# A change to a kernel

A Trainium2 kernel in raw Bass. Each change is traced through the code before it is run; then its result is given, and at the end why.

## The inputs

From the reference program:

~~~python
kernel_name = 'mk_gnn_preln_d2_gnn_r16_a24de4'
~~~

The reference program's inputs, by name, type and shape:

~~~text
x: float32 [6250, 256]
src: int32 [100000]
dst: int32 [100000]
L0_gnn_W0_self: float32 [256, 256]
L0_gnn_W0_neigh: float32 [256, 256]
L0_gnn_b0: float32 [256]
L0_gnn_W1_self: float32 [256, 256]
L0_gnn_W1_neigh: float32 [256, 256]
L0_gnn_b1: float32 [256]
L0_gnn_W2_self: float32 [256, 256]
L0_gnn_W2_neigh: float32 [256, 256]
L0_gnn_b2: float32 [256]
L1_gnn_Wq: float32 [256, 256]
L1_gnn_bq: float32 [256]
L1_gnn_Wk: float32 [256, 256]
L1_gnn_bk: float32 [256]
L1_gnn_Wv: float32 [256, 256]
L1_gnn_bv: float32 [256]
L1_gnn_Wo: float32 [256, 256]
L1_gnn_bo: float32 [256]
L1_gnn_W1: float32 [256, 512]
L1_gnn_b1: float32 [512]
L1_gnn_W2: float32 [512, 256]
L1_gnn_b2: float32 [256]
L1_gnn_bn1_g: float32 [256]
L1_gnn_bn1_b: float32 [256]
L1_gnn_bn2_g: float32 [256]
L1_gnn_bn2_b: float32 [256]
~~~

## The kernel

This version passes the check below. Parts that the changes do not touch are left out, as marked.

~~~python
from contextlib import ExitStack
import concourse.bass as bass
from concourse import mybir
P = 128
ALU = mybir.AluOpType
ACT = mybir.ActivationFunctionType
AX = mybir.AxisListType
F32 = mybir.dt.float32
BF16 = mybir.dt.bfloat16
I32 = mybir.dt.int32
I16 = mybir.dt.int16
BIG = 1.0e30
EPS = 1e-5
SLOPE = 0.2
HEADS = 8
BJ = 4
BE = P * BJ
SLOTS = 7
AHEAD = 4
BB = 14
SPLITS = 3
SPAN = 5
RAW = SLOTS
LATE = 4
def gnn_kernel(nc, x, src, dst, sage_w, sage_b, Wq, bq, Wk, bk, Wv, bv, Wo, bo, W1, b1, W2, b2,
               bn1_g, bn1_b, bn2_g, bn2_b, out):
    N, D = x.shape
    E = src.shape[0]
    DF = W1.shape[1]
    C = D // HEADS
    KD, KF = D // P, DF // P
    NT = -(-N // P)
    NP = NT * P
    NL = N - (NT - 1) * P
    NB = -(-E // BE)
    EP = NB * BE
    VS = D + HEADS
    RW = D + 2 * HEADS
    BATCH = BB * BE
    KS = NB // BB
    R = BB * HEADS
# ... lines 42 to 44 left out
    LOADS_BEHIND, STORES_BEHIND = 2, 3
    COLS = NB * BJ
    BT = 4
    BN = BT * P
    BATCHES = NT // BT
# ... lines 50 to 56 stand in the diff
    tables = [dram(f"h_table{i}", (NP, D)) for i in range(3)]
    early_tables = [None] + [dram(f"h_early{i}", (NP, D)) for i in range(1, 3)]
    x1_dram = dram("x1_dram", (P, NT, D))
    hln_dram = dram("hln_dram", (NT + LOADS_BEHIND, P, D))
    vs_table = dram("vs_table", (NP, VS))
    hc_dram = dram("hc_dram", (P, NT + STORES_BEHIND, KD * P))
# ... lines 63 to 70 stand in the diff
        def ps(name, shape):
            return ctx.enter_context(nc.psum_tensor(name, shape, F32))
        def sem(name):
            return ctx.enter_context(nc.semaphore(name))
        hN_words, ring_words = NT * D, SLOTS * BJ * VS
        o_se = 32256
        arena_words = 46252
        arena = sb("arena", [P, arena_words])
        h_nodes = arena[:, 0:hN_words].rearrange("p (t d) -> p t d", d=D)
        o_ring = hN_words
        ring = arena[:, o_ring:o_ring + ring_words].rearrange("p (s w) -> p s w", w=VS)
# ... lines 82 to 88 left out
        def place(words):
            of = arena[:, at_word[0]:at_word[0] + words]
# ... lines 91 to 160 left out
        NI = NB + SLOTS
# ... lines 162 to 166 left out
        HB = NB // 2
        o_raw = o_se + 6 * NI + 3 * BE
        raw_i = arena[0:HB, o_raw:o_raw + 4 * BE].bitcast(I32).rearrange("p (k h e) -> p k h e", k=2, h=2)
        raw_f = arena[0:HB, o_raw + 4 * BE:o_raw + 8 * BE].rearrange("p (k h e) -> p k h e", k=2, h=2)
        o_keep = o_raw + 8 * BE
        raw_ends = arena[0:HB, o_keep:o_keep + 8].bitcast(I32).rearrange("p (h c) -> p h c", h=2)
# ... lines 173 to 184 left out
        pads = arena[0:1, o_se + 4 * NI:o_se + 4 * NI + 3 * BE].bitcast(I32).rearrange("a (i e) -> a i e", e=BE)
# ... lines 186 to 191 left out
        bn6 = sb("bn6", [P, KD, NT + STORES_BEHIND, 6])
        raw6 = bn6[:, 1, 0:RAW * BJ, :]
        raw_words = bn6[:, 1, RAW * BJ:NT + STORES_BEHIND, :].rearrange("p t s -> p (t s)")
        raw_mv = raw_words[:, 0:2 * RAW * BJ].rearrange("p (m c) -> p m c", c=2)
        raw_scale, raw_shift = (raw_words[:, (2 + i) * RAW * BJ:(3 + i) * RAW * BJ] for i in range(2))
        bn2 = sb("bn2", [P, NT, 2])
        s_rest = bn6[:].rearrange("p f t s -> p (f t s)")[:, 0:NT * HEADS].rearrange("p (t h) -> p t h", h=HEADS)
        rstd = sb("rstd", [P, NT])
        shift = sb("shift", [P, NT])
# ... lines 201 to 204 left out
        col_of, at = {}, 0
        for name, v, k in (("bo", bo, KD), ("g1", bn1_g, KD), ("b1n", bn1_b, KD), ("g2", bn2_g, KD),
                           ("b2n", bn2_b, KD), ("b2", b2, KD), ("b1", b1, KF)):
            col_of[name] = (at, k, v)
            at += k
        def col(name, k):
# ... lines 211 to 217 stand in the diff
        marks_out = sem("marks_out")
        pads_made = sem("pads_made")
        passed = sem("passed")
        consts_made = sem("consts_made")
        ident_made = sem("ident_made")
# ... lines 223 to 239 left out
        def by_partition(table):
            return table.rearrange("(p t) d -> p t d", t=NT)
# ... lines 242 to 250 left out
        for i, (w, b) in enumerate(((Wq, bq), (Wk, bk), (Wv, bv))):
            setup_dmas.append((w_qkv[:, :, i * D:(i + 1) * D], w.rearrange("(k p) n -> p k n", p=P)))
            setup_dmas.append((b_qkv[:, i * D:(i + 1) * D], b.rearrange("(a d) -> a d", a=1).broadcast_to([P, D])))
        for name, (at, k, v) in col_of.items():
            for i in range(k):
# ... lines 256 to 287 stand in the diff
                act.dma_start(by_partition(early_tables[l])[:, NT - 1, :], zeros[:].bitcast(F32)).then_inc(const_in, 16)
            for to, of in late_dmas:
                act.dma_start(to, of).then_inc(const_in, 16)
        def setup_gpsimd(pool):
            pool.memset(pads[:, 0, :], NP).then_inc(pads_made, 1)
            pool.memset(pads[:, 1, :], -1).then_inc(pads_made, 1)
            pool.memset(pads[:, 2, :], 0).then_inc(pads_made, 1)
# ... lines 295 to 300 left out
            pool.memset(ring[:, :, D:D + 1], 1.0).then_inc(consts_made, 1)
            pool.memset(ones_c, 1.0).then_inc(consts_made, 1)
            pool.iota(starts_c, [[0, 1]], 0, P, allow_small_or_imprecise_dtypes=True).then_inc(consts_made, 1)
            pool.iota(blocks_c, [[1, NI]], -SLOTS, 0, allow_small_or_imprecise_dtypes=True).then_inc(consts_made, 1)
            pool.iota(batch_first[:], [[BB, KS + 1]], 0, 0, allow_small_or_imprecise_dtypes=True).then_inc(consts_made, 1)
        NCONST = 11
        def setup_vector(dve):
            dve.wait_ge(consts_made, NCONST)
# ... lines 309 to 315 stand in the diff
                ins.then_inc(walk_made, 1)
                dve.wait_ge(walk_made, step[0])
            link(dve.tensor_copy(raw_f, raw_i))
            link(dve.tensor_scalar(node_tile, raw_i[:, 1], 7, None, ALU.logical_shift_right))
            link(dve.tensor_scalar(raw_f[:, 1], raw_f[:, 1], float(NT), None, ALU.mult))
            link(dve.scalar_tensor_tensor(raw_f[:, 1], node_tile, float(1 - P * NT), raw_f[:, 1], ALU.mult, ALU.add))
            for k, to in ((0, dst_e[:]), (1, src_e[:, 0:COLS])):
                dve.wait_ge(walk_turned, k + 1)
                for h in range(2):
                    link(dve.tensor_copy(to[:, h * HB * BJ:(h + 1) * HB * BJ].rearrange("p (b j) -> p j b", j=BJ),
                                         banks[:, 2 * k + h, 0:HB * BJ].rearrange("p (j b) -> p j b", j=BJ)))
            assert step[0] == EDGES_TURNED
            dve.wait_ge(walk_turned, 3)
            link(dve.tensor_scalar(cmp_c[0:TC, 0:NB], banks[0:TC, 7, 0:NB], starts_c[0:TC], None, ALU.is_lt))
            link(dve.tensor_reduce(count_c[0:TC], cmp_c[0:TC, 0:NB], AX.X, ALU.add))
            link(dve.tensor_scalar(count_c[0:TC], count_c[0:TC], -1.0, 0.0, ALU.add, ALU.max))
            link(dve.tensor_scalar(cmp_c[0:NT], blocks_c[0:NT], count_c[0:NT], None, ALU.is_ge))
            dve.wait_ge(walk_turned, 5)
            link(dve.tensor_copy(row_f, banks[0:1, 6, 0:TC]))
            link(dve.scalar_tensor_tensor(tile_span[:], row_f[0:1, 1:TC], float(NB), row_f[0:1, 0:NT], ALU.mult, ALU.add))
            dve.wait_ge(walk_turned, 6)
            link(dve.tensor_tensor(need_f, banks[0:1, 5, 0:NI], blocks_c[0:1], ALU.add))
            link(dve.tensor_scalar(need_f, need_f, float(BJ), float(BJ), ALU.mult, ALU.add))
            assert step[0] == WALKED - 1
            dve.tensor_scalar(need[:], need_f, float(BJ), None, ALU.max).then_inc(walk_made, 1)
        EDGES_TURNED = 8
        WALKED = EDGES_TURNED + 9
        def batch_tables_vector(dve):
# ... lines 344 to 366 left out
            link(dve.tensor_tensor(left, one, joined, ALU.mult))
            link(dve.memset(left[:, 0:NB:BB], 0.0))
            link(dve.memset(right, 0.0))
            link(dve.tensor_tensor(right[:, 0:NB - 1], one[:, 0:NB - 1], joined[:, 1:NB], ALU.mult))
            link(dve.memset(right[:, BB - 1:NB:BB], 0.0))
            link(dve.tensor_scalar(run_marks[:], run_marks[:], -1.0, BIG, ALU.add, ALU.mult))
            link(dve.memset(batch_f[:, 0:2], 0.0))
            link(dve.tensor_scalar(batch_f[:, 2:KS + 2], banks[0:1, 5, SLOTS + BB - 1:NI:BB], -1.0, None, ALU.add))
# ... lines 375 to 377 left out
            def per_batch(a):
                return a.rearrange("a (k t) -> a k t", t=1).broadcast_to([1, KS + 1, NT])
            b_from, b_to = per_tile(row_f[0:1, 0:NT]), per_tile(row_f[0:1, 1:NT + 1])
            lo, hi = (unit_f[0:1, i] for i in range(2))
# ... lines 382 to 388 stand in the diff
            link(dve.tensor_tensor(keep_w[:, :, BE], raw_i[:, 0, :, BE - 1], raw_ends[:, :, 3], ALU.is_equal))
            link(dve.tensor_scalar(keep_w, keep_w, -1.0, BIG, ALU.add, ALU.mult))
            for h in range(2):
                link(dve.tensor_scalar(raw_16[:, h, :], raw_f[:, 0, h, :], raw_f[:, 0, h, 0:1], None, ALU.subtract))
            assert step[0] == TABLES
        TABLES = 34
        def batch_tables_scalar(act):
            act.wait_ge(tables_made, TABLES)
            for h in range(2):
                act.dma_start(keep_dram[h * HB * HEADS:(h + 1) * HB * HEADS, :].rearrange("(b q) e -> b q e", q=HEADS),
                              keep_w[:, h, :].rearrange("b (o e) -> b o e", o=1).broadcast_to([HB, HEADS, BE + 2])).then_inc(marks_out, 16)
                act.dma_start(dst16_dram[:, h * HB * BE:(h + 1) * HB * BE].rearrange("a (b e) -> (a b) e", e=BE),
                              raw_16[:, h, :]).then_inc(marks_out, 16)
        def walk_tables_tensor(pe):
# ... lines 403 to 405 left out
            for k in range(2):
                pe.wait_ge(walk_made, (1, 4)[k])
                for h in range(2):
                    for j in range(BJ):
                        last = pe.transpose(banks[:, 2 * k + h, j * HB:(j + 1) * HB], raw_f[:, k, h, j:BE:BJ], ident[0:HB, 0:HB])
                last.then_inc(walk_turned, 1)
            pe.wait_ge(walk_made, EDGES_TURNED)
            pe.matmul(banks[0:TC, 7, 0:NB], ones_row[0:1, 0:TC], dst_e[0:1, 0:COLS:BJ], start=True, stop=True).then_inc(walk_turned, 1)
            pe.matmul(banks[0:1, 4, 0:NB], ident[:, P - 1:P], dst_e[:, BJ - 1:COLS:BJ], start=True, stop=True).then_inc(walk_turned, 1)
            pe.wait_ge(walk_made, EDGES_TURNED + 3)
# ... lines 416 to 422 stand in the diff
        ln_var = sem("ln_var")
        ln_sqrt = sem("ln_sqrt")
        ln_fold = sem("ln_fold")
        ln_done = sem("ln_done")
        pad_zero = sem("pad_zero")
        stored0 = sem("stored0")
        x_tiles = x[0:(NT - 1) * P, :].rearrange("(t p) d -> p t d", p=P)
        def load_x(sp, g):
            t0, t1 = ln_groups[g]
            t1 = min(t1, NT - 1)
            sp.dma_start(h_nodes[:, t0:t1, :], x_tiles[:, t0:t1, :]).then_inc(ln_in[g], 16)
        def norm_x_sync(sp):
            for g in range(1, len(ln_groups)):
# ... lines 436 to 478 stand in the diff
                apart(pool)
                for j in range(BJ):
# ... lines 481 to 523 stand in the diff
        last_stored = [sem(f"last_stored{l}") for l in range(2)]
        LAST_STORES = 16 * (NT // GS + 2)
        LATE_STEPS = LATE + 2
        def late_ends_vector(dve):
            step = [0]
# ... lines 529 to 536 left out
            link(dve.tensor_scalar(late_ids, iota_n[:], float(NT), float(NT - 1), ALU.mult, ALU.add))
# ... lines 538 to 562 left out
        def late_rows_vector(dve, l):
            for b in range(LATE):
                dve.wait_ge(landed[b], since("landed", l, 16 * BJ))
                dve.wait_ge(late_found, l * LATE + b + 1)
                for i in range(2):
                    rows = ring[:, b * BJ + 2 * i:b * BJ + 2 * i + 2, 0:D]
# ... lines 569 to 574 left out
        W = {n: sem(n) for n in TOTAL if n != "landed"}
        landed = [sem(f"landed{s}") for s in range(SLOTS)]
# ... lines 577 to 586 left out
        def gathers(pool, w, width, may_fill):
            def rounds(i2):
                for half in range(2):
                    pool.wait_ge(idx_in[half], i2 * 16 + (w * HALF + 1) * 16)
                    for n in range(RAW if w == 0 and half == 0 and isinstance(i2, int) else 0, BB):
# ... lines 592 to 595 left out
                        for j in range(BJ):
                            pool.indirect_dma_start(ring[:, s * BJ + j, 0:width], None, table,
                                                    bass.IndirectOffsetOnAxis(idx_v[:, half, n * BJ + j:n * BJ + j + 1], 0)
                                                    ).then_inc(landed[s], 16)
# ... lines 600 to 602 left out
        def relay(sp, w):
            if w == 0:
                for half in range(2):
                    load_indices(sp, half, half)
                sp.sem_inc(W["slots_free"], SLOTS)
# ... lines 608 to 610 left out
            def ready(i, s):
                sp.wait_ge(landed[s], since("landed", w, (i + 1) * (16 * BJ)))
                if isinstance(i, int) and i == 0:
                    if w == 0:
                        sp.wait_ge(ln_done, NT + (s + 1) * BJ)
# ... lines 616 to 643 left out
        def base_and_span(dve, w, t):
            b0, b1 = span(dve, t)
            if w > 0 or not isinstance(t, int) or t > 0:
                dve.wait_ge(W["onehot_made"], since("onehot_made", w, (b0 + t) * BJ))
            dve.tensor_scalar(iota_t[:], iota_n[:], tile_base[:, bass.ds(t, 1)], None, ALU.add).then_inc(W["base_moved"], 1)
            return b0, b1
        def onehots(dve, w, t, b0, b1, behind_first=None):
            dve.wait_ge(W["base_moved"], since("base_moved", min(w, 3), t + 1))
            apart(dve)
            def of_block(b):
                for j in range(BJ):
                    dve.wait_ge(W["onehot_used"], since("onehot_used", w, (b + t) * BJ + j + 1))
                    dve.tensor_scalar(onehot[:, j, :], iota_t[:], dst_e[:, bass.ds(b * BJ + j, 1)], None,
                                      ALU.is_equal).then_inc(W["onehot_made"], 1)
            if behind_first is None:
                with dve.Fori(b0, b1 + 1) as b:
                    of_block(b)
            else:
                of_block(b0)
                behind_first()
                with dve.If(b0 < b1):
                    with dve.Fori(b0 + 1, b1 + 1) as b:
                        of_block(b)
        def sage_gpsimd(pool, l):
            if l == 0:
                raw_rows_gpsimd(pool)
                pool.wait_ge(stored0, 16 * len(ln_groups))
            else:
                pool.wait_ge(const_in, CONSTS)
# ... lines 673 to 675 left out
            def may_fill(i, s):
                if l > 0 and isinstance(i, int) and i == 0 and s == LATE:
                    pool.wait_ge(last_stored[l - 1], LAST_STORES)
                pool.wait_ge(W["slots_free"], since("slots_free", l, i * SLOTS + s + 1))
# ... lines 680 to 682 left out
        def sage_tensor(pe, l):
            if l == 0:
                walk_tables_tensor(pe)
                pe.wait_ge(walk_made, WALKED)
                pe.wait_ge(const_in, FIRST_CONSTS)
                pe.sem_inc(W["onehot_used"], BJ)
            else:
                pe.wait_ge(const_in, CONSTS)
                late_rows_tensor(pe, l)
            idle_ps = banks[:, 3 if l < 2 else 7, :]
            def sums(t):
                b0, b1 = span(pe, t)
# ... lines 695 to 745 left out
        def sage_vector(dve, l):
            def means(t):
# ... lines 748 to 750 left out
                dve.reciprocal(small[:, 1:2], small[:, 0:1]).then_inc(W["deg"], 1)
                dve.wait_ge(W["deg"], since("deg", l, 2 * t + 2))
                wait(dve, W["turned"], since("turned", l, t))
                dve.tensor_scalar(mean[:], agg[:, 0:D], small[:, 1:2], None, ALU.mult).then_inc(W["mean_made"], 1)
            def residual(t):
                dve.wait_ge(x_in, 16 * t + 16)
                dve.wait_ge(W["out_done"], since("out_done", l, t + 1))
                dve.tensor_tensor(h_nodes[:, t, :], dense[:, 0:D], x_tile[:], ALU.add).then_inc(W["h_made"], 1)
                dve.wait_ge(W["h_made"], since("h_made", l, t + 1))
                apart(dve)
                dve.bn_stats(stats6, h_nodes[:, t, :]).then_inc(x1_stats, 1)
                dve.wait_ge(x1_stats, 2 * t + 1)
                apart(dve)
                dve.bn_aggr(mean_var, stats6).then_inc(x1_stats, 1)
                dve.wait_ge(x1_stats, 2 * t + 2)
                dve.tensor_scalar(var_eps, mean_var[:, 1:2], EPS, None, ALU.add).then_inc(Q["var"], 1)
            def step(t):
                onehots(dve, l, t, *base_and_span(dve, l, t))
                means(t)
            def last_layer_step(t):
# ... lines 771 to 775 left out
                if there(t):
                    onehots(dve, l, t, *base_and_span(dve, l, t), behind_first=between)
                    means(t)
                else:
# ... lines 780 to 795 stand in the diff
                batch_tables_vector(dve)
                with dve.Fori(GS, 2 * GS) as t:
                    step(t)
                late_ends_vector(dve)
# ... lines 800 to 807 left out
        def sage_scalar(act, l):
            to = by_partition(tables[l + 1]) if l < 2 else x1_dram
            early = by_partition(early_tables[l + 1]) if l < 2 else None
            def own_rows(t):
                wait(act, W["turned"], since("turned", l, t))
                act.activation(h_self[:], h_nodes[:, t, :], ACT.Copy).then_inc(W["self_made"], 1)
# ... lines 814 to 817 left out
            def store(t, n=1):
                act.wait_ge(W["h_made"], since("h_made", l, t + n))
                if l == 2:
                    act.dma_start(to[:, bass.ds(t, n), :], h_nodes[:, bass.ds(t, n), :]).then_inc(W["stored"], 16)
                    return
                if not isinstance(t, int) or t < NT - 1:
                    act.dma_start(early[:, bass.ds(t, n), :], h_nodes[:, bass.ds(t, n), :]).then_inc(W["stored"], 16)
                act.dma_start(to[:, bass.ds(t, n), :], h_nodes[:, bass.ds(t, n), :]).then_inc(last_stored[l], 16)
            def step(t):
# ... lines 827 to 830 left out
                act.activation(h_nodes[:, t, :], dense[:, 0:D], ACT.Relu).then_inc(W["h_made"], 1)
# ... lines 832 to 837 left out
            def root_of(t):
                act.wait_ge(Q["var"], t + 1)
                act.activation(root, var_eps, ACT.Sqrt).then_inc(Q["sqrt"], 1)
# ... lines 841 to 875 left out
        Q = {n: sem(f"q_{n}") for n in ("var", "sqrt", "fold", "h_made", "turned", "lhs_made", "out_done",
                                        "taken", "step", "s_made", "hln_out", "vs_out")}
        stats6, mean_var, var_eps, root, scale1, shift1 = (
            small[:, a:b] for a, b in ((40, 46), (46, 48), (48, 49), (49, 50), (50, 51), (51, 52)))
        def norm_fold_vector(dve, t):
# ... lines 881 to 883 left out
            dve.reciprocal(scale1, root).then_inc(Q["fold"], 1)
            dve.wait_ge(Q["fold"], 2 * t + 1)
            dve.scalar_tensor_tensor(shift1, mean_var[:, 0:1], -1.0, scale1, ALU.mult, ALU.mult).then_inc(Q["fold"], 1)
            dve.wait_ge(Q["fold"], 2 * t + 2)
            apart(dve)
        def norm_scalar(act, t):
            wait(act, Q["turned"], t)
            wait(act, Q["hln_out"], 16 * t)
            act.wait_ge(Q["fold"], 2 * t + 2)
            apart(act)
            act.activation(hln, h_nodes[:, t, :], ACT.Relu, bias=shift1, scale=scale1).then_inc(Q["h_made"], 1)
# ... lines 895 to 915 left out
        def values_out_scalar(act, t):
            act.wait_ge(Q["taken"], t + 1)
            act.wait_ge(Q["s_made"], t + 1)
            act.dma_start(by_partition(vs_table)[:, bass.ds(t, 1), :], vs_tile.rearrange("p (o d) -> p o d", o=1)).then_inc(Q["vs_out"], 16)
        def project_vector(dve, t):
# ... lines 921 to 925 left out
            dve.tensor_tensor(qk[:, 0:D], qk[:, 0:D], qk[:, D:2 * D], ALU.mult).then_inc(Q["step"], 1)
# ... lines 927 to 930 left out
            dve.tensor_scalar(s_node[:, t, :], small[:, 8:8 + HEADS], float(C) ** -0.5, None, ALU.mult).then_inc(Q["step"], 1)
# ... lines 932 to 982 left out
        def attend_gpsimd(pool):
# ... lines 984 to 986 left out
            with pool.Fori(0, KS // 2) as k2:
                for half in range(2):
                    pool.wait_ge(cols_for[half], k2 * 16 + 16)
                    for s in range(BB):
                        pool.wait_ge(G["slot_free"], k2 * (2 * BB) + (half * BB + s + 1))
                        apart(pool)
                        for j in range(BJ):
                            at = (half * BB + s) * BJ + j
                            pool.indirect_dma_start(v_ring[:, at, 0:VS], None, vs_table,
                                                    bass.IndirectOffsetOnAxis(idx_v[:, half, s * BJ + j:s * BJ + j + 1], 0)
                                                    ).then_inc(landed_v[half * 2 + s // SLOTS], 16)
# ... lines 998 to 1048 left out
        def attend_tensor(pe):
# ... lines 1050 to 1053 left out
            def scores(k, c, half):
                s0, s1 = CHUNKS[c]
                for s in range(s0, s1):
                    for g in range(BJ):
                        at = (s - s0) * BE + g * P
# ... lines 1059 to 1153 left out
            def weigh(k):
                t0, t1 = tiles_of_batch(pe, k)
# ... lines 1156 to 1164 left out
                _, b1 = unit(pe, k, t0)
# ... lines 1166 to 1172 left out
                with pe.If(t1 > t0):
                    with pe.Fori(t0 + 1, t1 + 1) as t:
                        b0, b1 = unit(pe, k, t)
# ... lines 1176 to 1196 left out
        def attend_scalar(act):
# ... lines 1198 to 1214 left out
            def scores_in(k):
                for half in range(2):
                    act.wait_ge(landed_v[k % 2 * 2 + half], ROUND_DMAS * (k // 2 + 1))
                    blocks = slice(half * SLOTS, (half + 1) * SLOTS)
# ... lines 1219 to 1221 left out
            def softmax(k):
# ... lines 1223 to 1241 left out
                to = batch_slots(k).rearrange("p (s j) w -> p j s w", j=BJ)
# ... lines 1243 to 1268 left out
            def weigh(k):
                t0, t1 = tiles_of_batch(act, k)
# ... lines 1271 to 1302 left out
        def attend_vector(dve):
# ... lines 1304 to 1429 left out
            def attention(t, k):
# ... lines 1431 to 1447 left out
                dve.tensor_tensor(heads(mean[:]), heads(x_tile[:]), spread(den), ALU.mult).then_inc(G["attn_made"], 1)
            def out_stats(t, rows):
                dve.wait_ge(G["h_made"], (t + 1) * KD)
                apart(dve)
                for f in range(KD):
                    dve.bn_stats(bn6[:, f, bass.ds(t, 1), :].rearrange("p t s -> p (t s)"), rows[f]).then_inc(G["h_stats"], 1)
            def weighted(b, slot, s):
                v = v_ring[:, bass.ds(slot * BJ, BJ), 0:D].rearrange("p j (h c) -> p j h c", h=HEADS)
                w = back_w[:, :, bass.ds(s * HEADS, HEADS)].rearrange("p j (h o) -> p j h o", o=1)
                dve.tensor_tensor(v, v, w.broadcast_to([P, BJ, HEADS, C]), ALU.mult).then_inc(G["rows_ready"], 1)
# ... lines 1458 to 1462 left out
            def weigh(k, t0, t1):
# ... lines 1464 to 1467 left out
                def pairs(t, b0, b1):
# ... lines 1469 to 1472 left out
                _, b1 = unit(dve, k, t0)
                pairs(t0, k * BB, b1)
                with dve.If(t1 > t0):
                    with dve.Fori(t0 + 1, t1 + 1) as t:
                        b0, b1 = unit(dve, k, t)
# ... lines 1478 to 1489 left out
        F = {n: sem(f"f_{n}") for n in ("step", "var", "root", "hb_made", "f1_done", "f1_taken", "z_done", "z_made",
                                        "stats2", "x1_in", "zs_made", "turned", "o_made", "o_out")}
        var, scale, bias = (small[:, 40 + 2 * i:42 + 2 * i] for i in range(3))
        FOLD_STEPS = KD + 4
        def fold_norm(dve, w, gname, bname):
            n = w * FOLD_STEPS
            first, count = ((STORES_BEHIND, NT), (0, BATCHES + 1))[w]
            mv = small[:, 32:36].rearrange("p (f c) -> p f c", f=KD)
            g, b = (cols[:, col_of[name][0]:col_of[name][0] + KD] for name in (gname, bname))
            for f in range(KD):
                dve.bn_aggr(mv[:, f, :], bn6[:, f, first:first + count, :].rearrange("p t s -> p (t s)")).then_inc(F["step"], 1)
            n += KD
            dve.wait_ge(F["step"], n)
            dve.tensor_scalar(var, mv[:, :, 1], EPS, None, ALU.add).then_inc(F["var"], 1)
            dve.wait_ge(F["root"], w + 1)
# ... lines 1505 to 1511 left out
        def roots(act, w):
            act.wait_ge(F["var"], w + 1)
            act.activation(var, var, ACT.Sqrt).then_inc(F["root"], 1)
# ... lines 1515 to 1522 left out
        def feed_forward_vector(dve):
# ... lines 1524 to 1527 left out
            def norm(i):
                for f in range(KD):
                    dve.tensor_scalar(batch(i, f), batch(i, f), scale[:, f:f + 1], bias[:, f:f + 1], ALU.mult, ALU.add).then_inc(F["hb_made"], 1)
# ... lines 1531 to 1533 left out
            def residual(i):
# ... lines 1535 to 1542 left out
                for f in range(KD):
                    rows = h_cols[:, NT - 1, f, 0:NL] if isinstance(i, int) and i == BATCHES else batch(i, f)
                    dve.bn_stats(bn6[:, f, slot, :].rearrange("p t s -> p (t s)"), rows).then_inc(F["stats2"], 1)
# ... lines 1546 to 1553 left out
            for g, (t0, t1) in enumerate(out_groups):
                dve.wait_ge(F["turned"], g + 1)
                x1_g = x1_late[:, t0:t1, :].rearrange("p t d -> p (t d)")
                dve.tensor_tensor(x1_g, x1_g, turned_bank(g)[:, 0:(t1 - t0) * D], ALU.add).then_inc(F["o_made"], 1)
# ... lines 1558 to 1560 left out
        def feed_forward_tensor(pe):
# ... lines 1562 to 1592 left out
            for g, (t0, t1) in enumerate(out_groups):
# ... lines 1594 to 1598 left out
                for t in range(t0, t1):
                    for f in range(KD):
                        at = (t - t0) * D + f * P
                        last = pe.transpose(turned_bank(g)[:, at:at + P], h_cols[:, t, f, :], ident[:])
                last.then_inc(F["turned"], 1)
        def feed_forward_scalar(act):
            roots(act, 0)
            def take(i, half):
                for m in range(KF):
# ... lines 1608 to 1610 left out
                    act.activation(f1[:, half, m, 0:nodes_of(i)], banks[:, m, 0:nodes_of(i)], ACT.Relu,
                                   bias=col("b1", m)).then_inc(F["f1_taken"], 1)
# ... lines 1613 to 1619 left out
            for t0, t1 in out_groups:
                for f in range(KD):
                    of = h_cols[:, t0:t1, f, :]
                    act.activation(of, of, ACT.Identity, bias=bias[:, f:f + 1], scale=scale[:, f:f + 1]).then_inc(F["zs_made"], 1)
        def feed_forward_sync(sp):
            sp.wait_ge(G["dst_made"], KS)
            for to, of in ((w_1, W1), (w_2, W2)):
                sp.dma_start(to, of.rearrange("(k p) n -> p k n", p=P)).then_inc(late_in, 16)
            sp.wait_ge(G["a_used"], pairs_of(sp, NB - BB - 1 + SLOTS))
# ... lines 1629 to 1639 left out
            for g, (t0, t1) in enumerate(out_groups):
                sp.wait_ge(F["o_made"], g + 1)
                t1 = min(t1, NT - 1)
                sp.dma_start(out_t[:, t0:t1, :], x1_late[:, t0:t1, :]).then_inc(F["o_out"], 16)
# ... lines 1644 to 1646 left out
        def _(sp):
            setup_sync(sp)
            sp.wait_ge(walk_made, WALKED)
            for l in range(3):
                sage_sync(sp, l)
            attend_sync(sp)
# ... lines 1653 to 1661 stand in the diff
                sage_scalar(act, l)
            attend_scalar(act)
            feed_forward_scalar(act)
        @block.vector
# ... lines 1666 to 1672 stand in the diff
            feed_forward_vector(dve)
        @block.tensor
        def _(pe):
            for l in range(3):
                sage_tensor(pe, l)
# ... lines 1678 to 1680 left out
        def _(pool):
# ... lines 1682 to 1685 left out
_INS = ["x", "src", "dst"] + [f"L0_gnn_{n}" for i in range(3) for n in (f"W{i}_self", f"W{i}_neigh", f"b{i}")] + [
# ... lines 1687 to 1706 left out
~~~

## The check

Each version is built for the chip and then run in the instruction-level simulator with its race detector on. The run must end, and the outputs must be finite and agree with the reference within bounds. A version can fail by a data race, a semaphore race, a deadlock, NaN or inf, wrong values, a read of memory that it has not written, or a refusal by the build. The simulator fills memory that was never written with NaN and refuses most reads of bytes that still belong to an earlier tile.

## Change 1, to the kernel above

~~~diff
--- before.py
+++ after.py
@@ -50,7 +50,7 @@
     GO = 7
     GS = 8
     ROUNDS = NB // SLOTS
-    assert NB % SLOTS == 0 and NB % (2 * BB) == 0 and KD == 2 and R <= P and BB == 2 * SLOTS
+    assert E % BE and E // BE == NB - 1 and NB % SLOTS == 0 and NB % (2 * BB) == 0 and KD == 2 and R <= P and BB == 2 * SLOTS
     assert NT % GS == 1 and NT % GO == 0 and BATCHES % 2 == 0 and NT - BATCHES * BT == 1
     def dram(name, shape, dt=F32):
         return nc.dram_tensor(name, shape, dt, kind="Internal").ap()
@@ -63,8 +63,6 @@
     s_dram = dram("s_dram", (2 * NP + P, DW), BF16)
     keep_dram = dram("keep_dram", (NB * HEADS, BE + 2), BF16)
     dst16_dram = dram("dst16_dram", (1, EP), I16)
-    dst_ext = dram("dst_ext", (1, EP + BE), I32)
-    src_ext = dram("src_ext", (1, EP), I32)
     with ExitStack() as ctx:
         def sb(name, shape, dt=F32):
             return ctx.enter_context(nc.sbuf_tensor(name, shape, dt))
@@ -211,7 +209,6 @@
             return cols[:, col_of[name][0] + k:col_of[name][0] + k + 1]
         const_in = sem("const_in")
         raw_in = sem("raw_in")
-        ext_in = sem("ext_in")
         edges_in = sem("edges_in")
         ends_in = sem("ends_in")
         tables_made = sem("tables_made")
@@ -256,32 +253,32 @@
                 setup_dmas.append((cols[:, at + i:at + i + 1], v[i * P:(i + 1) * P].rearrange("(p a) -> p a", a=1)))
         first_dmas, late_dmas = setup_dmas[0:3], setup_dmas[3:]
         FIRST_CONSTS, CONSTS = 16 * len(first_dmas), 16 * (len(setup_dmas) + 2)
+        EDGE_DMAS, END_DMAS = 8, 8
         def setup_sync(sp):
             sp.dma_start(raw_idx[:].rearrange("p (b j) -> p b j", j=BJ),
                          src[0:RAW * BE].rearrange("(b p j) -> p b j", p=P, j=BJ)).then_inc(raw_in, 16)
             load_x(sp, 0)
-            sp.dma_start(dst_ext[0:1, 1:1 + E].rearrange("a (r c) -> (a r) c", r=32),
-                         dst.rearrange("(r c) -> r c", r=32)).then_inc(ext_in, 16)
-            sp.dma_start(src_ext[0:1, 0:E].rearrange("a (r c) -> (a r) c", r=32),
-                         src.rearrange("(r c) -> r c", r=32)).then_inc(ext_in, 16)
             sp.wait_ge(pads_made, 3)
-            sp.dma_start(dst_ext[0:1, 0:1], pads[:, 1, 0:1]).then_inc(ext_in, 16)
-            sp.dma_start(dst_ext[0:1, 1 + EP:BE + EP], pads[:, 1, 0:BE - 1]).then_inc(ext_in, 16)
-            sp.dma_start(dst_ext[0:1, 1 + E:1 + EP], pads[:, 0, 0:EP - E]).then_inc(ext_in, 16)
-            sp.dma_start(src_ext[0:1, E:EP], pads[:, 2, 0:EP - E]).then_inc(ext_in, 16)
+            whole, rest = E // BE, E % BE
+            for k, of in ((0, dst), (1, src)):
+                rows = of[0:whole * BE].rearrange("(b e) -> b e", e=BE)
+                sp.dma_start(raw_i[:, k, 0, :], rows[0:HB]).then_inc(edges_in, 16)
+                sp.dma_start(raw_i[0:HB - 1, k, 1, :], rows[HB:NB - 1]).then_inc(edges_in, 16)
+                sp.dma_start(raw_i[HB - 1:HB, k, 1, 0:rest], of[whole * BE:E].rearrange("(a e) -> a e", a=1)).then_inc(edges_in, 16)
+                sp.dma_start(raw_i[HB - 1:HB, k, 1, rest:BE], pads[:, 2 * k, rest:BE]).then_inc(edges_in, 16)
             norm_x_sync(sp)
-            sp.wait_ge(ext_in, 16 * 6)
-            for k, of in ((0, dst_ext[0:1, 1:1 + EP]), (1, src_ext[0:1, :])):
-                for h in range(2):
-                    sp.dma_start(raw_i[:, k, h, :],
-                                 of[:, h * HB * BE:(h + 1) * HB * BE].rearrange("a (b e) -> (a b) e", e=BE)).then_inc(edges_in, 16)
-            for c, of in ((0, dst_ext[0:1, 0:EP]), (1, dst_ext[0:1, BE:BE + EP])):
-                for h in range(2):
-                    blocks = of[:, h * HB * BE:(h + 1) * HB * BE].rearrange("a (b e) -> (a b) e", e=BE)
-                    sp.dma_start(raw_ends[:, h, 2 * c:2 * c + 2], blocks[:, 0:2]).then_inc(ends_in, 16)
-        def setup_scalar(act):
             for to, of in first_dmas:
-                act.dma_start(to, of).then_inc(const_in, 16)
+                sp.dma_start(to, of).then_inc(const_in, 16)
+            pairs = dst[BE - 1:BE - 1 + (NB - 2) * BE].rearrange("(b e) -> b e", e=BE)[:, 0:2]
+            last_pair = dst[(NB - 1) * BE - 1:(NB - 1) * BE + 1].rearrange("(a e) -> a e", a=1)
+            sp.dma_start(raw_ends[0:1, 0, 0:1], pads[:, 1, 0:1]).then_inc(ends_in, 16)
+            sp.dma_start(raw_ends[1:HB, 0, 0:2], pairs[0:HB - 1]).then_inc(ends_in, 16)
+            sp.dma_start(raw_ends[0:HB - 1, 1, 0:2], pairs[HB - 1:NB - 2]).then_inc(ends_in, 16)
+            sp.dma_start(raw_ends[HB - 1:HB, 1, 0:2], last_pair).then_inc(ends_in, 16)
+            sp.dma_start(raw_ends[:, 0, 2:4], pairs[0:HB]).then_inc(ends_in, 16)
+            sp.dma_start(raw_ends[0:HB - 2, 1, 2:4], pairs[HB:NB - 2]).then_inc(ends_in, 16)
+            sp.dma_start(raw_ends[HB - 2:HB - 1, 1, 2:4], last_pair).then_inc(ends_in, 16)
+            sp.dma_start(raw_ends[HB - 1:HB, 1, 3:4], pads[:, 1, 0:1]).then_inc(ends_in, 16)
         def late_setup_scalar(act):
             act.wait_ge(consts_made, NCONST)
             for l in range(1, 3):
@@ -309,7 +306,7 @@
             dve.tensor_scalar(ident[:], iota_n[:], part[:, 0:1], None, ALU.is_equal).then_inc(ident_made, 1)
         def walk_tables_vector(dve):
             TC = NT + 1
-            dve.wait_ge(edges_in, 64)
+            dve.wait_ge(edges_in, 16 * EDGE_DMAS)
             step = [0]
             def link(ins):
                 step[0] += 1
@@ -382,7 +379,7 @@
             link(dve.tensor_tensor(lo, b_from, per_batch(batch_first[:]), ALU.max))
             link(dve.scalar_tensor_tensor(hi, per_batch(batch_first[:]), float(BB - 1), b_to, ALU.add, ALU.min))
             link(dve.scalar_tensor_tensor(unit_table[:].rearrange("a (k t) -> a k t", t=NT), hi, 256.0, lo, ALU.mult, ALU.add))
-            dve.wait_ge(ends_in, 64)
+            dve.wait_ge(ends_in, 16 * END_DMAS)
             link(dve.memset(keep_w, 0.0))
             link(dve.tensor_tensor(keep_w[:, :, 0], raw_i[:, 0, :, 0], raw_ends[:, :, 0], ALU.is_equal))
             link(dve.tensor_tensor(keep_w[:, :, 1:BE], raw_i[:, 0, :, 1:BE], raw_i[:, 0, :, 0:BE - 1], ALU.is_equal))
@@ -416,7 +413,7 @@
             pe.matmul(banks[0:1, 6, 0:TC], count_c[0:TC], ident[0:TC, 0:TC], start=True, stop=True).then_inc(walk_turned, 1)
             pe.wait_ge(walk_made, EDGES_TURNED + 4)
             pe.matmul(banks[0:1, 5, 0:NI], ones_c[0:NT], cmp_c[0:NT], start=True, stop=True).then_inc(walk_turned, 1)
-        ln_groups = [(0, 4), (4, 13), (13, 25), (25, 37), (37, NT)]
+        ln_groups = [(0, 4), (4, 13), (13, 25), (25, 37), (37, 45), (45, NT)]
         ln_in = [sem(f"ln_in{g}") for g in range(len(ln_groups))]
         ln_stats = sem("ln_stats")
         ln_aggr = sem("ln_aggr")
@@ -436,43 +433,102 @@
                 load_x(sp, g)
             sp.wait_ge(pad_zero, 1)
             sp.dma_start(h_nodes[0:NL, NT - 1, :], x[(NT - 1) * P:N, :]).then_inc(ln_in[-1], 16)
+        raw_groups = [(0, 1)] + [(b, min(b + 2, RAW)) for b in range(1, RAW, 2)]
+        norm_order = [("x", 0), ("x", 1), ("x", 2), ("x", 3), ("r", 0), ("r", 1), ("x", 4), ("x", 5), ("r", 2), ("r", 3)]
+        assert len(norm_order) == len(ln_groups) + len(raw_groups)
+        def norm_group(kind, g):
+            if kind == "x":
+                t0, t1 = ln_groups[g]
+                return (t1 - t0, [h_nodes[:, t, :] for t in range(t0, t1)], bn6[:, 0, t0:t1, :], bn2[:, t0:t1, :],
+                        rstd[:, t0:t1], shift[:, t0:t1])
+            m0, m1 = (b * BJ for b in raw_groups[g])
+            return m1 - m0, [ring[:, m, 0:D] for m in range(m0, m1)], raw6[:, m0:m1, :], raw_mv[:, m0:m1, :], raw_scale[:, m0:m1], raw_shift[:, m0:m1]
+        def norm_place(kind, g):
+            at = norm_order.index((kind, g))
+            return at, sum(norm_group(*of)[0] for of in norm_order[0:at + 1])
+        def norm_stats_vector(dve, kind, g):
+            n, rows, six, mv, scale, _ = norm_group(kind, g)
+            _, upto = norm_place(kind, g)
+            if kind == "x":
+                dve.wait_ge(ln_in[g], 32 if ln_groups[g][1] == NT else 16)
+            for i in range(n):
+                if kind == "r" and i % BJ == 0:
+                    dve.wait_ge(landed[raw_groups[g][0] + i // BJ], 16 * BJ)
+                dve.bn_stats(six[:, i, :], rows[i]).then_inc(ln_stats, 1)
+            dve.wait_ge(ln_stats, upto)
+            for i in range(n):
+                dve.bn_aggr(mv[:, i, :], six[:, i, :]).then_inc(ln_aggr, 1)
+            dve.wait_ge(ln_aggr, upto)
+            dve.tensor_scalar(scale, mv[:, :, 1], EPS, None, ALU.add).then_inc(ln_var, 1)
+        def norm_fold_rows_vector(dve, kind, g):
+            _, _, _, mv, scale, moved = norm_group(kind, g)
+            at, _ = norm_place(kind, g)
+            dve.wait_ge(ln_sqrt, at + 1)
+            dve.reciprocal(scale, scale).then_inc(ln_fold, 1)
+            dve.wait_ge(ln_fold, 2 * at + 1)
+            dve.scalar_tensor_tensor(moved, mv[:, :, 0], -1.0, scale, ALU.mult, ALU.mult).then_inc(ln_fold, 1)
         def norm_x_vector(dve):
             dve.memset(h_nodes[:, NT - 1, :], 0.0).then_inc(pad_zero, 1)
-            def fold(g):
-                t0, t1 = ln_groups[g]
-                dve.wait_ge(ln_sqrt, g + 1)
-                dve.reciprocal(rstd[:, t0:t1], rstd[:, t0:t1]).then_inc(ln_fold, 1)
-                dve.wait_ge(ln_fold, 2 * g + 1)
-                dve.scalar_tensor_tensor(shift[:, t0:t1], bn2[:, t0:t1, 0], -1.0, rstd[:, t0:t1],
-                                         ALU.mult, ALU.mult).then_inc(ln_fold, 1)
-            for g, (t0, t1) in enumerate(ln_groups):
-                dve.wait_ge(ln_in[g], 32 if t1 == NT else 16)
-                for t in range(t0, t1):
-                    dve.bn_stats(bn6[:, 0, t, :], h_nodes[:, t, :]).then_inc(ln_stats, 1)
-                dve.wait_ge(ln_stats, t1)
-                for t in range(t0, t1):
-                    dve.bn_aggr(bn2[:, t, :], bn6[:, 0, t, :]).then_inc(ln_aggr, 1)
-                dve.wait_ge(ln_aggr, t1)
-                dve.tensor_scalar(rstd[:, t0:t1], bn2[:, t0:t1, 1], EPS, None, ALU.add).then_inc(ln_var, 1)
-                if g:
-                    fold(g - 1)
-            fold(len(ln_groups) - 1)
-        def norm_x_scalar(act):
-            rows = by_partition(tables[0])
-            for g in range(len(ln_groups) + 1):
-                if g < len(ln_groups):
+            norm_stats_vector(dve, "x", 0)
+            norm_fold_rows_vector(dve, "x", 0)
+            walk_tables_vector(dve)
+            norm_stats_vector(dve, "x", 1)
+            norm_stats_vector(dve, "x", 2)
+            norm_fold_rows_vector(dve, "x", 1)
+            norm_stats_vector(dve, "x", 3)
+            norm_fold_rows_vector(dve, "x", 2)
+            norm_stats_vector(dve, "r", 0)
+            norm_fold_rows_vector(dve, "x", 3)
+            norm_stats_vector(dve, "r", 1)
+            norm_fold_rows_vector(dve, "r", 0)
+            norm_stats_vector(dve, "x", 4)
+            norm_fold_rows_vector(dve, "r", 1)
+            norm_stats_vector(dve, "x", 5)
+            norm_fold_rows_vector(dve, "x", 4)
+            norm_fold_rows_vector(dve, "x", 5)
+        def norm_ring_vector(dve):
+            norm_stats_vector(dve, "r", 2)
+            norm_stats_vector(dve, "r", 3)
+            norm_fold_rows_vector(dve, "r", 2)
+            norm_fold_rows_vector(dve, "r", 3)
+        def norm_rows_scalar(act):
+            rows_out = by_partition(tables[0])
+            def root(kind, g):
+                at, _ = norm_place(kind, g)
+                scale = norm_group(kind, g)[4]
+                act.wait_ge(ln_var, at + 1)
+                act.activation(scale, scale, ACT.Sqrt).then_inc(ln_sqrt, 1)
+            def norm(kind, g):
+                n, rows, _, _, scale, moved = norm_group(kind, g)
+                at, _ = norm_place(kind, g)
+                act.wait_ge(ln_fold, 2 * at + 2)
+                for i in range(n):
+                    act.activation(rows[i], rows[i], ACT.Relu, bias=moved[:, i:i + 1], scale=scale[:, i:i + 1]).then_inc(ln_done, 1)
+                if kind == "x":
                     t0, t1 = ln_groups[g]
-                    act.wait_ge(ln_var, g + 1)
-                    act.activation(rstd[:, t0:t1], rstd[:, t0:t1], ACT.Sqrt).then_inc(ln_sqrt, 1)
-                if g:
-                    t0, t1 = ln_groups[g - 1]
-                    act.wait_ge(ln_fold, 2 * g)
-                    for t in range(t0, t1):
-                        act.activation(h_nodes[:, t, :], h_nodes[:, t, :], ACT.Relu, bias=shift[:, t:t + 1],
-                                       scale=rstd[:, t:t + 1]).then_inc(ln_done, 1)
                     act.wait_ge(ln_done, t1)
-                    act.dma_start(rows[:, t0:t1, :], h_nodes[:, t0:t1, :]).then_inc(stored0, 16)
-        raw_groups = [(0, 1)] + [(b, min(b + 2, RAW)) for b in range(1, RAW, 2)]
+                    act.dma_start(rows_out[:, t0:t1, :], h_nodes[:, t0:t1, :]).then_inc(stored0, 16)
+            root("x", 0)
+            norm("x", 0)
+            root("x", 1)
+            root("x", 2)
+            norm("x", 1)
+            root("x", 3)
+            norm("x", 2)
+            root("r", 0)
+            norm("x", 3)
+            root("r", 1)
+            root("x", 4)
+            root("x", 5)
+            norm("x", 4)
+            norm("x", 5)
+            norm("r", 0)
+            norm("r", 1)
+            root("r", 2)
+            root("r", 3)
+            norm("r", 2)
+            norm("r", 3)
+            act.wait_ge(stored0, 16 * len(ln_groups))
         def raw_rows_gpsimd(pool):
             pool.wait_ge(raw_in, 16)
             for s in range(RAW):
@@ -481,43 +537,6 @@
                     pool.indirect_dma_start(ring[:, s * BJ + j, 0:D], None, x,
                                             bass.IndirectOffsetOnAxis(raw_idx[:, s * BJ + j:s * BJ + j + 1], 0)
                                             ).then_inc(landed[s], 16)
-        def raw_stats_vector(dve, g):
-            b0, b1 = raw_groups[g]
-            m0, m1 = b0 * BJ, b1 * BJ
-            for b in range(b0, b1):
-                dve.wait_ge(landed[b], 16 * BJ)
-                for m in range(b * BJ, b * BJ + BJ):
-                    dve.bn_stats(raw6[:, m, :], ring[:, m, 0:D]).then_inc(ln_stats, 1)
-            dve.wait_ge(ln_stats, NT + m1)
-            for m in range(m0, m1):
-                dve.bn_aggr(raw_mv[:, m, :], raw6[:, m, :]).then_inc(ln_aggr, 1)
-            dve.wait_ge(ln_aggr, NT + m1)
-            dve.tensor_scalar(raw_scale[:, m0:m1], raw_mv[:, m0:m1, 1], EPS, None, ALU.add).then_inc(ln_var, 1)
-        def raw_fold_vector(dve, g):
-            m0, m1 = (b * BJ for b in raw_groups[g])
-            dve.wait_ge(ln_sqrt, len(ln_groups) + g + 1)
-            dve.reciprocal(raw_scale[:, m0:m1], raw_scale[:, m0:m1]).then_inc(ln_fold, 1)
-            dve.wait_ge(ln_fold, 2 * (len(ln_groups) + g) + 1)
-            dve.scalar_tensor_tensor(raw_shift[:, m0:m1], raw_mv[:, m0:m1, 0], -1.0, raw_scale[:, m0:m1],
-                                     ALU.mult, ALU.mult).then_inc(ln_fold, 1)
-        def raw_rows_scalar(act):
-            def root(g):
-                m0, m1 = (b * BJ for b in raw_groups[g])
-                act.wait_ge(ln_var, len(ln_groups) + g + 1)
-                act.activation(raw_scale[:, m0:m1], raw_scale[:, m0:m1], ACT.Sqrt).then_inc(ln_sqrt, 1)
-            def norm(g):
-                m0, m1 = (b * BJ for b in raw_groups[g])
-                act.wait_ge(ln_fold, 2 * (len(ln_groups) + g) + 2)
-                for m in range(m0, m1):
-                    act.activation(ring[:, m, 0:D], ring[:, m, 0:D], ACT.Relu, bias=raw_shift[:, m:m + 1],
-                                   scale=raw_scale[:, m:m + 1]).then_inc(ln_done, 1)
-            root(0)
-            norm(0)
-            for g in range(1, len(raw_groups)):
-                root(g)
-                if g > 1:
-                    norm(g - 1)
-            norm(len(raw_groups) - 1)
         late_ends_made = sem("late_ends_made")
         late_found = sem("late_found")
         late_added = sem("late_added")
@@ -780,16 +799,8 @@
                     between()
                 if there(t - 5):
                     project_vector(dve, t - 5)
-            def raw_rows():
-                for g in range(1, len(raw_groups)):
-                    raw_stats_vector(dve, g)
-                    if g > 1:
-                        raw_fold_vector(dve, g - 1)
-                raw_fold_vector(dve, len(raw_groups) - 1)
             if l == 0:
-                raw_stats_vector(dve, 0)
-                raw_fold_vector(dve, 0)
-                onehots(dve, 0, 0, *base_and_span(dve, 0, 0), behind_first=raw_rows)
+                onehots(dve, 0, 0, *base_and_span(dve, 0, 0), behind_first=lambda: norm_ring_vector(dve))
                 means(0)
                 with dve.Fori(1, GS) as t:
                     step(t)
@@ -1653,9 +1664,7 @@
             feed_forward_sync(sp)
         @block.scalar
         def _(act):
-            norm_x_scalar(act)
-            setup_scalar(act)
-            raw_rows_scalar(act)
+            norm_rows_scalar(act)
             sage_scalar(act, 0)
             batch_tables_scalar(act)
             for l in range(1, 3):
@@ -1666,7 +1675,6 @@
         def _(dve):
             setup_vector(dve)
             norm_x_vector(dve)
-            walk_tables_vector(dve)
             for l in range(3):
                 sage_vector(dve, l)
             attend_vector(dve)
~~~

### Trace

1. The hunks, in order.
   - Assert: adds `E % BE and E // BE == NB - 1`.
   - DRAM: drops `dst_ext`, `src_ext`.
   - Semaphores: drops `ext_in`.
   - `setup_sync`: fills `raw_i` (8 DMAs, `edges_in`) and `raw_ends` (8 DMAs, `ends_in`) straight from `dst`, `src`, `pads`. It also takes over `first_dmas` (`const_in`).
   - Vector waits: `edges_in` and `ends_in` go from 64 to 128.
   - `ln_groups`: five groups become six, so `ln_in` has six semaphores.
   - Norm helpers: rewritten around `norm_order`, over `bn6`, `bn2`, `rstd`, `shift`, `raw6`, `raw_mv`, `raw_scale`, `raw_shift`, and the `ln_*` semaphores.
   - Old raw helpers: removed. In `sage_vector`, `behind_first` is now `norm_ring_vector`.
   - Scalar and Vector programs: `norm_rows_scalar` alone; `walk_tables_vector` sits inside `norm_x_vector`.

2. Sizes. `NT % 8 == 1`, `NT % 7 == 0` and `NT - 4*BATCHES == 1` with even `BATCHES` fit NT=49, used below. NB is a multiple of 28: NB=196, HB=98. E is 100000 by the printed shape of `src` and BE is 512, so the new assert on E can be computed: 160 edges are left over, and 195 is NB - 1. Its first part only demands a partly filled last block, and `NB = -(-E // BE)` then gives `E // BE == NB - 1` automatically. The old code DMAed `pads[:, 0, 0:EP - E]`, which would have been empty for a whole multiple, so the assert is consistent.

3. Is every word of `raw_i` written with the same data? For h=0, rows 0..97 come from `rows[0:HB]`. For h=1, partitions 0..96 come from `rows[HB:NB - 1]`, 97 rows. Partition 97 takes `of[whole*BE:E]` in columns 0:rest and `pads[:, 2 * k, rest:BE]` in the remainder. k=0 picks pad 0 (NP) and k=1 picks pad 2 (zero), as before. Destinations are disjoint and shapes match. `sp.wait_ge(pads_made, 3)` precedes the pad reads. Eight DMAs times 16 is 128, all needed by `dve.wait_ge(edges_in, 16 * EDGE_DMAS)`, so no partial count can satisfy it.

4. `raw_ends`: block b formerly had columns 0:2 = dst[b*BE-1], dst[b*BE], and columns 2:4 = dst[(b+1)*BE-1], dst[(b+1)*BE]. `pairs[i]` is dst[(i+1)*BE-1], dst[(i+1)*BE], for i up to NB-3.
   - Columns 0:2: block 1 gets pairs[0]; block HB gets pairs[HB-1]; block NB-2 gets pairs[NB-3]; block NB-1 gets `last_pair`.
   - Columns 2:4: block 0 gets pairs[0]; block HB gets pairs[HB]; block NB-3 gets pairs[NB-3]; block NB-2 gets `last_pair`; column 3 of block NB-1 gets -1.
   The end of the `pairs` slice is (NB-1)*BE-1, below E. `last_pair` ends at (NB-1)*BE+1, which is at most E because the remainder is nonzero.

5. Two words stay unwritten: column 1 of block 0 and column 2 of block NB-1. Are they read? The printed consumers take `raw_ends[:, :, 0]` and `raw_ends[:, :, 3]` only. Both columns are complete. This closes on the `keep_w` lines; eight DMAs give the 128 of `ends_in`.

6. Could `pads` be overwritten before the two late -1 DMAs read it? They are covered by `ends_in`, not `edges_in`, while Vector writes walk and batch tables earlier. `pads` occupies `o_se + 4*NI` for 3*BE words, and `o_raw = o_se + 6*NI + 3*BE` leaves space for six NI strips beside it. `raw_i`, `raw_f` and `raw_ends` lie above. The definitions of `unit_f`, `one`, `left` and the others are left out; no printed line places one on `pads`. This stays a residual risk.

7. Counts of the norm stages. `raw_groups` is (0,1),(1,3),(3,5),(5,7), so 6+4=10 matches `norm_order`. Group row counts in that order are 4,9,12,12,4,8,8,4,8,8, with running totals 4,13,25,37,41,49,57,61,69,77. Vector issues stats x0,x1,x2,x3,r0,r1,x4,x5, then r2,r3: the same order. Each `ln_stats` and `ln_aggr` wait therefore demands every increment issued so far. Folds go x0,x1,x2,x3,r0,r1,x4,x5,r2,r3; `2 * at + 1` is exact each time.

8. Scalar roots go x0,x1,x2,x3,r0,r1,x4,x5,r2,r3, so `ln_sqrt` also follows `at`. Norms go x0..x5, then r0..r3. For x, `ln_done` reaches 4,13,25,37,45,49, exactly `t1`. For r it then reaches 53, 61, 69, 77. The relay's `NT + (s + 1) * BJ` asks 53 for slot 0, 57 for slot 1, 77 for slot 6, in ring order. Only this engine increments it, and the Trainium skill ("PSUM — Partial Sum Buffer") calls its queue strict FIFO.

9. Does the interleaving lock up?
   - Vector x0 stats give var 1; root x0; fold x0 needs sqrt 1. Norm x0 needs fold 2.
   - After the walk, stats x1 and x2 give var 3; Scalar has roots x1, x2 before norm x1; fold x1 needs sqrt 2.
   - Middle: stats r0 give var 5, root r0 runs before norm x3, which needs fold 8; fold x3 needs only sqrt 4. Stats r1 give var 6, fold r0 needs sqrt 5, stats x4 give var 7, fold r1 needs sqrt 6.
   - End: stats x5 give var 8, fold x4 and x5 need 7 and 8. Roots x4, x5 come before norm x4.
   - r2, r3: stats give 9, 10, roots follow norm r1, folds need 9, 10.
   No cycle appears. The raw gathers feeding r0 are issued by `raw_rows_gpsimd` before the pool's `stored0` wait.

10. Does the walk in the middle wait on anything later? It needs `edges_in`, whose DMAs precede `norm_x_sync`, and `walk_turned` from the tensor program. That program starts with `walk_tables_tensor`, whose printed waits are on `walk_made`. `pad_zero` is raised by the first instruction of `norm_x_vector`, so the sync queue also proceeds to `first_dmas`. The walk uses arena words from `o_se` and PSUM banks, disjoint from `h_nodes` and `ring`.

11. Last x group: tiles 45..48. `load_x` covers 45:48 and the tail DMA covers tile 48, both on `ln_in[5]`, giving 32. The (37,45) group gives 16. The memset of tile 48 is ordered before the tail DMA by `pad_zero`, and before stats through `ln_in`. Buffers: `raw6` takes 28 entries of `bn6[:, 1]`, and the rest is 24*6=144 words against 112 used. x uses `bn6[:, 0]`. Nothing overlaps.

12. Data hazards inside a group: six is waited through `ln_stats`, mv through `ln_aggr`, scale through `ln_var` and `ln_sqrt`, moved through `ln_fold`. Rows are rewritten only after their stats completed. Stores follow `ln_done` at t1. The final `act.wait_ge(stored0, 96)` matches six stores, as does the pool's wait; it also protects `h_nodes` from later overwrites.

13. `const_in` now mixes sync DMAs with the late Scalar ones. Could late ones meet `FIRST_CONSTS` = 48 at the tensor wait? The call of `late_setup_scalar` is left out. DMAs from one issuer had no completion order before either ("DMA: Bandwidth & Descriptors" states completion is not FIFO per issuing engine), so the mix alone adds no early-count possibility if that call follows tensor progress. Its place cannot be read.

14. Removed names: `ext_in` had no printed wait outside `setup_sync`. One semaphore goes and one `ln_in` is added, so the count is unchanged.

15. Weighing: orders, counts and edge addresses close. The riskiest new access is the sparse `raw_ends` fill, closed by the column 0 and column 3 reads under `ends_in` 128. The late read of `pads` and the shared `const_in` remain unseen risks. The forecast is a pass.

Verdict before the run: it passes the check (chance of passing: 77 in 100).

### Result

The version passed the check. It also gave the right result on a Trainium2 chip.

## Why change 1 passed

A near version failed with a data race:

~~~text
RaceCondition: Single-core race (core 0)
WRITE(arena) without proper synchronization with prior op READ(arena) that updates stored0 to 16, but this WRITE only waited on stored0 >= 0. The prior op is SDMA packets on HWDGE queue of Activation (qActDynamicHW) engines 0,1,2,3,4,5,6,7,8,9,10,11,12,13,14,15 (#0 on engine 0).
Prior Instruction I-12864 : ACT DMACopy wait:S[ln_done]>=4 out=[dt.float32@h_table0_set:[[12544, 128], [1, 1024]]] in=[dt.float32@arena_set:[[46252, 128], [1, 1024]]] queue=qActDynamicHW mode=Copy oob_is_err=True cce_op=AluOpType.bypass single_packet=False ant_dge_precooked=True  update:S[stored0]+=16
[cut]
~~~

From that version to this one:

~~~diff
--- before.py
+++ after.py
@@ -529,4 +529,5 @@
             norm("r", 2)
             norm("r", 3)
+            act.wait_ge(stored0, 16 * len(ln_groups))
         def raw_rows_gpsimd(pool):
             pool.wait_ge(raw_in, 16)
~~~

The tightest spot is the reuse of `h_nodes`. Each x group is stored to `h_table0` by a DMA that reads the arena, and layer 0 later overwrites those tiles with `act.activation(h_nodes[:, t, :], dense[:, 0:D], ACT.Relu)`. The first seven blocks come from raw gathers of `x`, ahead of the pool's `stored0` wait, so that wait need not cover tile 0.

The added `act.wait_ge(stored0, 16 * len(ln_groups))` asks for 96 from six stores before `sage_scalar`. Without it, the near version raced. The message names the store behind `ln_done>=4` (1024 words, four tiles of 256) and a later arena write that waited on `stored0 >= 0`. That writer is cut off; it is likely the Relu above.

The kernel before the change has no such printed wait. There, `setup_scalar` issued `first_dmas` on the Activation queue behind the stores, and `pe.wait_ge(const_in, FIRST_CONSTS)` preceded the sums. Likely that queue order protected the reads: the DMA page says that, within one queue of one engine, a later completion guarantees earlier reads finished. Moving `first_dmas` to `sp` removed it. The deciding rule is that the overwrite must be ordered behind the store's read, by a wait on the store's completion or, as likely before the change, on that of a later DMA on the same queue and the same DMA engines; it fits the message and agrees with the DMA page.

The trace in hindsight. Step 12 decided it: the final wait "also protects `h_nodes` from later overwrites", and 96 for six stores is right. It did not see why the wait became necessary. Step 13 looked at the moved `first_dmas` only for early counts on `const_in` and missed that their Activation queue position had likely ordered the stores. Steps 6 and 13 rested on left-out lines: the overlays near `pads` and the call of `late_setup_scalar`. The pass shows neither caused a reported failure in this run, without proving their order. The message's 12544 and 1024 confirm NT=49 with D=256.

To carry over. When setup DMAs move from one issuing queue to another, check which earlier DMAs on the old queue were covered only through the moved DMAs' semaphore, and whether an explicit completion wait now guards reuse of the buffers those earlier DMAs read.
